# Gated delta-rule attention followed by a routed column FFN

A Trainium2 kernel in raw Bass, and a series of changes to it. Each change is traced through the code, then its result is given.

Five engine programs run side by side and are ordered by hand-placed semaphores, with `Chain` making an engine wait on its own previous instruction. The first phase walks NT = 32 token tiles: the sync engine loads tokens and stores the residual sum, the tensor engine projects and runs the chunked recurrence, and the other engines normalise, decay and solve. It also routes each row and scatters it by expert into `xs_dram`. The second phase takes NM = 80 row tiles in 20 rounds of MQ = 4, with its buffers laid over first-phase ones: the sync engine loads rows and expert weights, the tensor engine transposes and multiplies, the scalar engine applies Gelu, and the vector engine adds and normalises. The pool engine finishes each tile in `z[u]` and adds it to the output by an indirect accumulating transfer, and counting semaphores such as `m_free`, `m_xsb` and `m_v` hand each slot on.

## The inputs

The reference program's inputs, by name, type and shape:

~~~text
L0_attn_x: float32 [4, 2048, 512]
L0_attn_Wq: float32 [512, 512]
L0_attn_Wk: float32 [512, 512]
L0_attn_Wv: float32 [512, 512]
L0_attn_Wg: float32 [512, 512]
L0_attn_Wb: float32 [512, 512]
L0_attn_Wa: float32 [16, 512]
L0_attn_dt_bias: float32 [16]
L0_attn_A_log: float32 [16]
L0_attn_norm_w: float32 [32]
L0_attn_Wo: float32 [512, 512]
L0_attn_bo: float32 [512]
L0_ffn_col_emb: float32 [16, 512]
L0_ffn_gate_w1: float32 [512, 256]
L0_ffn_gate_b1: float32 [256]
L0_ffn_gate_w2: float32 [256, 16]
L0_ffn_gate_b2: float32 [16]
L0_ffn_W_cols: float32 [16, 512, 128]
L0_ffn_b_cols: float32 [16, 128]
L0_ffn_proj_w: float32 [2048, 512]
L0_ffn_proj_b: float32 [512]
L0_ffn_ln_g: float32 [512]
L0_ffn_ln_b: float32 [512]
~~~

## The kernel

This version passes the check below. Parts that the changes do not touch are left out, as marked.

~~~python
import math
from contextlib import ExitStack
import concourse.bass as bass
from concourse import mybir
F32 = mybir.dt.float32
I32 = mybir.dt.int32
U32 = mybir.dt.uint32
ALU = mybir.AluOpType
ACT = mybir.ActivationFunctionType
AX = mybir.AxisListType
B, L, D = 4, 2048, 512
H, DH = 16, 32
P = 128
KD = D // P
HP = P // DH
T = 64
NT = L // T
BL = P // T
TB = B // BL
BT = B * T
C = DH
NC = T // C
CS = C // 2
G = KD * B
NP = 5
E, N = 16, 128
HID = 256
ROWS = B * L
XSW = D + 4
SHARE = ROWS + 2 * P
PADROW = E // 2 * SHARE
MQ = 4
NM = -(-(ROWS // P + E - 1) // MQ) * MQ
RSQRT_GUESS = float(0x5f3759df)
NEG = -1.0e30
WID = [CS - 1 - s for s in range(CS - 1)]
PACKS = [(0, 1, 14), (2, 3, 10), (4, 5, 6), (7, 8, 9, 11, 12, 13)]
ORDER = [s for pack in PACKS for s in pack]
OFF = [G * sum(WID[s] for s in ORDER[:ORDER.index(t)]) for t in range(CS - 1)]
NPAIR = G * sum(WID)
GU = G // 2
NW = 3
TURNS = [("pair", 0, 1, i) for i in range(len(PACKS))] + [
# ... lines 44 to 50 left out
BANK = {use: n % NW for n, use in enumerate(TURNS)}
class Chain:
    def __init__(self, eng, sem):
        self.eng, self.sem, self.n = eng, sem, 0
    def __call__(self, ins, behind=0):
        self.n += 1
        ins.then_inc(self.sem, 1)
        self.eng.wait_ge(self.sem, self.n - behind)
    def restart(self):
        self.eng.sem_inc(self.sem, -self.n)
        self.n = 0
def sandwich_kernel(nc, x, w_in, wa, dt_bias, a_log, norm_w, wo, bo, col_emb, gw1, gb1, gw2, gb2,
                    w_cols, b_cols, proj_w, proj_b, ln_g, ln_b,
                    c_sq, c_sel, c_mask, c_iota, c_pad, c_tok, c_row, c_col, out, xs_dram):
    with ExitStack() as ctx:
        def sb(name, shape, dt=F32):
            return ctx.enter_context(nc.sbuf_tensor(name, shape, dt))
        def ps(name, shape):
            return ctx.enter_context(nc.psum_tensor(name, shape, F32))
        def sem(name):
            return ctx.enter_context(nc.semaphore(name))
# ... lines 72 to 116 left out
        A = [sb(f"A{c}", [P, G, 2, C]) for c in range(NC)]
# ... lines 118 to 121 left out
        S = sb("S", [P, G, DH])
        Sd = sb("Sd", [P, G, DH])
        U = sb("U", [P, G, C])
# ... lines 125 to 133 left out
        oh = sb("oh", [P, TB, E])
        base = sb("base", [P, E])
        slotf = sb("slotf", [P, TB])
        slot = sb("slot", [P, TB], I32)
# ... lines 138 to 147 left out
        ce = qsq[0][0:E, :]
        tabf = A[0][:].rearrange("p g a t -> p (g a t)")[:, 0:6 * P].rearrange("p (n m) -> p n m", n=6)
        vT_flat, beta_flat, eg_flat, dec_flat = (a[:].rearrange("p g t -> p (g t)") for a in (vT, beta, eg, dec))
        kq_flat = kq[:].rearrange("p g c a t -> p (g c a t)")
        sel_flat = sel[:].rearrange("p s l -> p (s l)")
        w_flat = w_sb[:].rearrange("p k n -> p (k n)")
        def side_by_side(flat, at, n, width):
            return [flat[:, at + i * width:at + (i + 1) * width] for i in range(n)]
        wc = [a.rearrange("p (k n) -> p k n", k=KD) for a in side_by_side(w_flat, 0, MQ, D)]
        pw = side_by_side(w_flat, MQ * D, MQ, D)
        pb_sb, lg_sb, lb_sb = side_by_side(w_flat, 2 * MQ * D, 3, D)
        xs = side_by_side(w_flat, (2 * MQ + 3) * D, MQ, XSW)
        pad = w_flat[:, (2 * MQ + 3) * D + MQ * XSW:(2 * MQ + 3) * D + (MQ + 1) * XSW]
        xsb = [a[:, n * D:(n + 1) * D] for a in (vT_flat, beta_flat) for n in range(2)]
        ya = [a[:, n * D:(n + 1) * D] for a in (eg_flat, dec_flat) for n in range(2)]
        z = side_by_side(sel_flat, 0, MQ, D)
        xsT = [a.rearrange("p (k t) -> p k t", k=KD) for a in side_by_side(kq_flat, 0, 2, D)]
        hm = side_by_side(kq_flat, 2 * D, 2, P)
        tb2, tb3 = (a.rearrange("p (e m) -> p e m", e=E) for a in side_by_side(sel_flat, 0, 2, E * P))
        krow = sb("krow", [P, P])
        col = sb("col", [P, 5, E])
        at = 0
        def in_qr(*shape, dt=F32):
            nonlocal at
            n = math.prod(shape)
            a, at = qr[0][:, at:at + n], at + n
            dims = {f"d{i}": d for i, d in enumerate(shape)}
            names = " ".join(dims)
            return a.bitcast(dt).rearrange(f"p ({names}) -> p {names}", **dims)
        tb = in_qr(3, E)
        tab = in_qr(2, P, dt=I32)
        cnt = in_qr(E, dt=I32)
        toki = in_qr(MQ, dt=I32)
        bc = in_qr(MQ)
        wtok = in_qr(MQ, 2)
        mst = in_qr(2, 6)
        ymv = in_qr(MQ, 2)
        yr = in_qr(MQ)
        zmv = in_qr(MQ, 2)
        zr = in_qr(MQ)
        work = [ps(f"work{i}", [P, 512]) for i in range(NW)]
        kkq = ps("kkq", [P, G, 2, C])
        uk = ps("uk", [P, G, C])
        uq = ps("uq", [P, G, C])
        su = ps("su", [P, G, DH])
        kkq_flat = kkq[:].rearrange("p g a t -> p (g a t)")
        m_tp = [w[:] for w in work[0:2]]
        m_hp = [a[:].rearrange("p g t -> p (g t)")[:, 0:P] for a in (uk, uq)]
        m_yp = [kkq_flat[:, n * D:(n + 1) * D] for n in range(2)]
        loaded = sem("loaded")
        dve_step, act_step, pool_step = sem("dve_step"), sem("act_step"), sem("pool_step")
        names = """x_loaded xt_free xres_loaded x1_free x1_ready store_done
            x_norm_ready norm_ready xn_ready xT_full xT_ready alpha_full la_e_ready la_l_ready la_ready lax_ready
            G_full g_copied gT_ready diff_ready dec_ready eg_ready
            qk_full q_sq_ready ss_full q_r_ready qraw_free kq_free kq_ready_pe kq_ready_p
            v_full beta_full gate_full vb_ready beta_ready vb_free gate_ready sg_free
            pair_full pr_copied pr_ready pairs_free kkq_full kkq_free A_ready kt_ready kd_ready kqd_ready
            uk_full uq_free corr_full delT_ready S_ready S_ready_p su_full Sd_ready o_full
            o_sq_ready rms_full o_r_ready ctx_raw o_copied ctx_ready wo_full zn_ready y_ready
            xf_ready xfT_full xfT_ready ss_ready hid_full h_ready logits_full lg_ready sig_ready d_ready e_ready
            oh_ready rank_full slot_ready scat_done
            ce_sq ce_n ce_T base_ready setup_v setup_a table_ready
            m_xs_p m_xsb m_t m_t_free m_xsT m_h m_h_free m_hm m_y m_y_free m_v m_r m_n m_free m_t_done m_wfree m_pad
            """.split()
        s = {n: sem(n) for n in names}
        m_add = [sem(f"m_add{pair}") for pair in range(MQ // 2)]
        m_xs, m_wc = ([sem(f"{n}{u}") for u in range(MQ)] for n in ("m_xs", "m_wc"))
        work_free = [sem(f"work{i}_free") for i in range(NW)]
        def bank(*use):
            return work[BANK[use]][:]
        def bank_free(*use):
            return work_free[BANK[use]]
        def unit(a, hp):
            return a[:, hp * GU:(hp + 1) * GU]
        def flat(a):
            return a.rearrange("p g t -> p (g t)")
        def per_chunk(a):
            return a.rearrange("p (g c t) -> p g c t", g=GU, c=NC)
# ... lines 226 to 229 left out
        loads = [
            (squares[:], c_sq), (sel[:], c_sel), (mask[:], c_mask), (iota[:], c_iota), (tok0[:], c_tok), (krow[:], c_row), (col[:], c_col),
            (w_sb[:], w_in.rearrange("(k p) n -> p k n", p=P)),
            (wa_sb[:], wa.rearrange("(k p) n -> p k n", p=P)),
# ... lines 234 to 240 left out
        ALL = 16 * len(loads)
        @block.sync
        def _(sp):
            for dst, src in loads:
                sp.dma_start(dst, src).then_inc(loaded, 16)
            def load_tokens(i):
                sp.wait_ge(s["xt_free"], 1)
                sp.sem_inc(s["xt_free"], -1)
                for bl in range(BL):
                    sp.dma_start(xt[bl * T:(bl + 1) * T], x_v[bl, bass.ds(i, 1)].rearrange("i t b d -> (i t) b d"))\
                        .then_inc(s["x_loaded"], 16)
            def add_and_store(i):
                sp.wait_ge(s["x1_free"], 1)
                sp.sem_inc(s["x1_free"], -1)
                for bl in range(BL):
                    sp.dma_start(x1[bl * T:(bl + 1) * T], x_v[bl, bass.ds(i, 1)].rearrange("i t b d -> (i t) b d"))\
                        .then_inc(s["xres_loaded"], 16)
                sp.wait_ge(s["x1_ready"], 1)
                sp.sem_inc(s["x1_ready"], -1)
                for bl in range(BL):
                    sp.dma_start(out_v[bl, bass.ds(i, 1)].rearrange("i t b d -> (i t) b d"), x1[bl * T:(bl + 1) * T])\
                        .then_inc(s["store_done"], 16)
                sp.wait_ge(s["store_done"], 16 * BL)
                sp.sem_inc(s["store_done"], -(16 * BL))
            load_tokens(0)
            load_tokens(1)
            with sp.Fori(0, NT - 2) as i:
                load_tokens(i + 2)
                add_and_store(i)
            load_tokens(NT - 1)
            add_and_store(NT - 2)
            add_and_store(NT - 1)
            sp.wait_ge(s["table_ready"], 1)
            sp.sem_inc(s["table_ready"], -1)
            for dst, src in ((pad, c_pad), (pb_sb, proj_b.partition_broadcast(P)), (lg_sb, ln_g.partition_broadcast(P)),
                             (lb_sb, ln_b.partition_broadcast(P))):
                sp.dma_start(dst, src).then_inc(s["m_pad"], 16)
            sp.wait_ge(s["m_pad"], 64)
            sp.sem_inc(s["m_pad"], -64)
            for e in range(E):
                behind = nc.sync.value_load(cnt[0:1, e:e + 1], min_val=0, max_val=PADROW)
                sp.dma_start(xs_dram[bass.ds(behind, P)], pad).then_inc(s["m_pad"], 16)
            sp.dma_start(xs_dram[PADROW:PADROW + P], pad).then_inc(s["m_pad"], 16)
            sp.wait_ge(s["m_pad"], 16 * (E + 1))
            sp.sem_inc(s["m_pad"], -(16 * (E + 1)))
            sp.wait_ge(s["scat_done"], 16 * TB * NT)
            with sp.Fori(0, NM // MQ) as q:
                for u in range(MQ):
                    e_m = nc.sync.value_load(tab[0:1, 0, bass.ds(q * MQ + u, 1)], min_val=0, max_val=E - 1)
                    r_m = nc.sync.value_load(tab[0:1, 1, bass.ds(q * MQ + u, 1)], min_val=0, max_val=PADROW)
                    sp.wait_ge(s["m_free"], 1)
                    sp.sem_inc(s["m_free"], -1)
                    sp.wait_ge(s["m_t_done"], 1)
                    sp.sem_inc(s["m_t_done"], -1)
                    sp.dma_start(xs[u], xs_dram[bass.ds(r_m, P)]).then_inc(m_xs[u], 16)
                    sp.wait_ge(s["m_wfree"], 1)
                    sp.sem_inc(s["m_wfree"], -1)
                    sp.dma_start(wc[u], w_cols[bass.ds(e_m, 1)].rearrange("e (k p) n -> p (e k) n", p=P))\
                        .then_inc(m_wc[u], 16)
                    sp.dma_start(bc[:, u:u + 1], b_cols[bass.ds(e_m, 1)].rearrange("e n o -> (e n) o"))\
                        .then_inc(m_wc[u], 16)
                    sp.dma_start(pw[u], proj_w[bass.ds(e_m, 1)].rearrange("e n d -> (e n) d")).then_inc(m_wc[u], 16)
        @block.tensor
        def _(pe):
            def into(*use):
                pe.wait_ge(bank_free(*use), 1)
                pe.sem_inc(bank_free(*use), -1)
                return bank(*use)
            def project(name, j, hp, half):
                use = (name, hp if name != "qk" else 2 * j + hp)
                w = bank(*use) if half else into(*use)
                hg = 2 * hp + half
                for f in range(KD):
# ... lines 314 to 317 left out
            def squares_sum(n):
                pe.wait_ge(s["q_sq_ready"], 1)
                pe.sem_inc(s["q_sq_ready"], -1)
                w = into("ss", n)
                pe.matmul(w, blk1, qsq[n % 2][:], start=True, stop=True).then_inc(s["ss_full"], 1)
            def turn(name, src, n):
                w = into(name, n)
                for half in range(2):
                    f = 2 * n + half
                    for tb in range(TB):
                        mm = pe.transpose(w[:, half * BT + tb * P:half * BT + (tb + 1) * P], src[:, tb, f * P:(f + 1) * P], ident)
                mm.then_inc(s[name + "_full"], 1)
            def on_tiles(half, full, product):
                for g in range(half * GU, (half + 1) * GU):
                    for h in range(HP):
                        mm = product(g, slice(DH * h, DH * h + DH), slice(DH * h, DH * h + CS))
                if half and full:
                    mm.then_inc(s[full], 1)
            def key_products(c, half):
                if not half:
                    pe.wait_ge(s["kkq_free"], 1)
                    pe.sem_inc(s["kkq_free"], -1)
                on_tiles(half, "kkq_full", lambda g, q, q_half: pe.matmul(
                    kkq[q, g], kq[q, g, c, 0, :], kq[q, g, c].rearrange("p a t -> p (a t)"), start=True, stop=True))
# ... lines 342 to 358 left out
            def first_half_to_u(c, half):
                if not half:
                    pe.wait_ge(s["delT_ready"], 1)
                    pe.sem_inc(s["delT_ready"], -1)
                on_tiles(half, "corr_full", lambda g, q, q_half: pe.matmul(
                    uk[q, g, CS:C], delT[c][q_half, g, :], A[c][q_half, g, 0, CS:C],
                    start=False, stop=True, skip_group_check=True))
            def state_to_outputs(c, half):
                if not half:
                    pe.wait_ge(s["uq_free"], 1)
                    pe.sem_inc(s["uq_free"], -1)
                on_tiles(half, None, lambda g, q, q_half: pe.matmul(
                    uq[q, g], S[q, g, :], kqd[c][q, g, 1, :], start=(g == 0), stop=True, skip_group_check=True))
            def chunk_to_outputs(c, half):
                on_tiles(half, "o_full", lambda g, q, q_half: pe.matmul(
                    uq[q, g], delT[c][q, g, :], A[c][q, g, 1, :], start=False, stop=True, skip_group_check=True))
# ... lines 375 to 382 left out
            def log_alpha(tb):
                w = bank("alpha") if tb else into("alpha")
                for f in range(KD):
                    mm = pe.matmul(w[:, tb * H:(tb + 1) * H], xT[:, f, tb * P:(tb + 1) * P], wa_sb[:, f, :],
                                   start=(f == 0), stop=(f == KD - 1))
                if tb == TB - 1:
                    mm.then_inc(s["alpha_full"], 1)
# ... lines 390 to 398 left out
            def outputs_squares_sum(hp):
                pe.wait_ge(s["o_sq_ready"], 1)
                pe.sem_inc(s["o_sq_ready"], -1)
                w = into("rms", hp)
                pe.matmul(w, blk1, osq[hp], start=True, stop=True).then_inc(s["rms_full"], 1)
            def output_projection(tb):
                w = into("wo", tb)
                for hg in range(KD):
                    mm = pe.matmul(w, flat(ctxT[:, hg * B + tb * BL:hg * B + (tb + 1) * BL, :]), wo_sb[:, hg, :],
                                   start=(hg == 0), stop=(hg == KD - 1))
                mm.then_inc(s["wo_full"], 1)
            def gate_hidden():
                w = into("hid")
                for n in range(HID // P):
                    for f in range(KD):
                        mm = pe.matmul(w[:, n * BT:(n + 1) * BT], gw1_sb[:, f, n * P:(n + 1) * P], xfT[:, f, :],
                                       start=(f == 0), stop=(f == KD - 1))
                mm.then_inc(s["hid_full"], 1)
# ... lines 417 to 430 left out
            def ranks():
# ... lines 432 to 442 left out
                mm.then_inc(s["rank_full"], 1)
            def step(p, chain, after, ahead):
                if chain:
                    spread_pairs(0, 1, 0)
# ... lines 447 to 588 left out
            pe.wait_ge(loaded, ALL)
            pe.wait_ge(s["ce_n"], 1)
            pe.sem_inc(s["ce_n"], -1)
            for k in range(KD):
                mm = pe.transpose(work[0][:, k * E:(k + 1) * E], ce[:, k * P:(k + 1) * P], ident[0:E, 0:E])
            mm.then_inc(s["ce_T"], 1)
            step(1, False, False, True)
            step(0, True, False, True)
# ... lines 597 to 601 left out
            with pe.Fori(0, NM // MQ):
                def turn_rows(u):
                    pe.wait_ge(m_xs[u], 16)
                    pe.sem_inc(m_xs[u], -16)
                    pe.sem_inc(s["m_xs_p"], 1)
                    pe.wait_ge(s["m_t_free"], 1)
                    pe.sem_inc(s["m_t_free"], -1)
                    for f in range(KD):
                        mm = pe.transpose(m_tp[u % 2][:, f * P:(f + 1) * P], xs[u][:, f * P:(f + 1) * P], ident)
                    mm.then_inc(s["m_t"], 1)
                def neurons(u):
                    pe.wait_ge(m_wc[u], 48)
                    pe.sem_inc(m_wc[u], -48)
                    pe.wait_ge(s["m_xsT"], 1)
                    pe.sem_inc(s["m_xsT"], -1)
                    pe.wait_ge(s["m_h_free"], 1)
                    pe.sem_inc(s["m_h_free"], -1)
                    for f in range(KD):
                        mm = pe.matmul(m_hp[u % 2], wc[u][:, f, :], xsT[u % 2][:, f, :],
                                       start=(f == 0), stop=(f == KD - 1))
                    mm.then_inc(s["m_h"], 1)
                def columns_result(u):
                    pe.wait_ge(s["m_hm"], 1)
                    pe.sem_inc(s["m_hm"], -1)
                    pe.wait_ge(s["m_y_free"], 1)
                    pe.sem_inc(s["m_y_free"], -1)
                    pe.matmul(m_yp[u % 2], hm[u % 2], pw[u], start=True, stop=True).then_inc(s["m_y"], 1)
                for stage, u in ((turn_rows, 0), (turn_rows, 1), (neurons, 0), (neurons, 1), (turn_rows, 2), (columns_result, 0),
                                 (turn_rows, 3), (columns_result, 1), (neurons, 2), (neurons, 3), (columns_result, 2),
# ... lines 631 to 633 left out
        def _(act):
            link = Chain(act, act_step)
            def load_ln_exp():
                nc.scalar.preload_act_table_set("natural_log_exp_and_others")
            def norm_tokens(dst, src, r, nm, ready):
                for tb in range(TB):
                    link(nc.scalar.activation(dst[:, tb, 0:D], src[:, tb, :], ACT.Identity,
                                              scale=r[:, tb:tb + 1], bias=nm[:, tb:tb + 1]))
                    act.sem_inc(ready, 1)
# ... lines 643 to 652 left out
            def copy_outputs(c):
                act.wait_ge(s["o_full"], 1)
                act.sem_inc(s["o_full"], -1)
                link(nc.scalar.activation(oT[:, :, c * C:(c + 1) * C], uq[:], ACT.Copy))
                act.sem_inc(s["uq_free"], 1)
            def copy_turned(name, dst, ready, n):
                act.wait_ge(s[name + "_full"], 1)
                act.sem_inc(s[name + "_full"], -1)
                link(nc.scalar.activation(dst[:, 2 * n:2 * n + 2, :].rearrange("p k t -> p (k t)"), bank(name, n), ACT.Copy))
                act.sem_inc(bank_free(name, n), 1)
                act.sem_inc(ready, 1)
# ... lines 664 to 690 left out
            def pair_decays(hp):
                act.wait_ge(s["diff_ready"], 1)
                act.sem_inc(s["diff_ready"], -1)
                link(nc.scalar.activation(flat(unit(dec, hp)), flat(unit(dec, hp)), ACT.Exp))
                act.sem_inc(s["dec_ready"], 1)
            def square_outputs(hp):
                nc.scalar.activation(osq[hp], flat(unit(oT, hp)), ACT.Square).then_inc(s["o_sq_ready"], 1)
            def inverse_rms(hp):
                r = qr[hp][:]
                act.wait_ge(s["rms_full"], 1)
                act.sem_inc(s["rms_full"], -1)
                link(nc.scalar.activation(r, bank("rms", hp), ACT.Ln, scale=1.0 / DH, bias=eps6[:]))
                act.sem_inc(bank_free("rms", hp), 1)
                nc.scalar.activation(r, r, ACT.Exp, scale=-0.5).then_inc(s["o_r_ready"], 1)
            def sigmoid(name, hp, dst):
                act.wait_ge(s[name + "_full"], 1)
                act.sem_inc(s[name + "_full"], -1)
                return nc.scalar.activation(dst, bank(name, hp), ACT.Sigmoid)
            def copy_values(hp):
                act.wait_ge(s["v_full"], 1)
                act.sem_inc(s["v_full"], -1)
                link(nc.scalar.activation(flat(unit(vT, hp)), bank("v", hp), ACT.Copy))
                act.sem_inc(bank_free("v", hp), 1)
            def step(p, chain, after, ahead):
                if ahead:
                    act.wait_ge(s["x_norm_ready"], 1)
# ... lines 717 to 765 left out
                def next_gate(hp):
                    act.wait_ge(s["sg_free"], 1)
                    act.sem_inc(s["sg_free"], -1)
                    link(sigmoid("gate", hp, sg[:]))
                    act.sem_inc(s["gate_ready"], 1)
# ... lines 771 to 782 left out
                def next_beta(hp):
                    link(sigmoid("beta", hp, flat(unit(beta, hp))))
                    act.sem_inc(bank_free("beta", hp), 1)
                    act.sem_inc(s["beta_ready"], 1)
# ... lines 787 to 820 left out
            load_ln_exp()
            act.wait_ge(s["setup_v"], 1)
            act.sem_inc(s["setup_v"], -1)
            link(nc.scalar.activation(neg_a[:], neg_a[:], ACT.Exp))
            act.sem_inc(s["setup_a"], 1)
            link(nc.scalar.activation(junk[0:E, 0, :], ce, ACT.Square, accum_out=ce_s[:, 0:1]))
            act.sem_inc(s["ce_sq"], 1)
            link.restart()
            step(1, False, False, True)
            step(0, True, False, True)
            with act.Fori(0, NT // 2 - 1):
                step(1, True, True, True)
                step(0, True, True, True)
            step(1, True, True, False)
            step(0, False, True, False)
            with act.Fori(0, NM // MQ):
                def copy_turned_rows(u):
                    act.wait_ge(s["m_t"], 1)
                    act.sem_inc(s["m_t"], -1)
                    act.sem_inc(s["m_t_done"], 1)
                    link(nc.scalar.activation(xsT[u % 2].rearrange("p k t -> p (k t)"), m_tp[u % 2], ACT.Copy))
                    act.sem_inc(s["m_t_free"], 1)
                    act.sem_inc(s["m_xsT"], 1)
                def activate(u):
                    act.wait_ge(s["m_h"], 1)
                    act.sem_inc(s["m_h"], -1)
                    link(nc.scalar.activation(hm[u % 2], m_hp[u % 2], ACT.Gelu, bias=bc[:, u:u + 1]))
                    act.sem_inc(s["m_h_free"], 1)
                    act.sem_inc(s["m_hm"], 1)
                for stage, u in ((copy_turned_rows, 0), (copy_turned_rows, 1), (activate, 0), (activate, 1),
                                 (copy_turned_rows, 2), (copy_turned_rows, 3), (activate, 2), (activate, 3)):
                    stage(u)
                link.restart()
        @block.gpsimd
        def _(pool):
            link = Chain(pool, pool_step)
            def decay_state(p, c):
                pool.wait_ge(s["S_ready_p"], 1)
                pool.sem_inc(s["S_ready_p"], -1)
                nc.gpsimd.tensor_tensor(Sd[:], S[:], eg_end[p][:, :, c:c + 1].to_broadcast([P, G, DH]), ALU.mult)\
                    .then_inc(s["Sd_ready"], 1)
            def decay_k_and_q(c):
                link(nc.gpsimd.tensor_tensor(kqd[c][:], kq[:, :, c], eg[:, :, c * C:(c + 1) * C].unsqueeze(2).to_broadcast([P, G, 2, C]),
                                             ALU.mult))
                pool.sem_inc(s["kqd_ready"], 1)
            def pairs_times_beta(c, j):
                pool.wait_ge(s["pr_copied"], 1)
                pool.sem_inc(s["pr_copied"], -1)
                for t0 in range(CS - 1):
                    a = pairs[j][:, OFF[t0]:OFF[t0] + G * WID[t0]].rearrange("p (g t) -> p g t", g=G)
                    t = c * C + j * CS + t0 + 1
                    ins = nc.gpsimd.tensor_tensor(a, a, beta[:, :, t:t + WID[t0]], ALU.mult)
                ins.then_inc(s["pr_ready"], 1)
            def step(p, chain, after, ahead, added):
                if chain:
                    decay_state(p, 0)
# ... lines 877 to 885 left out
                if ahead:
                    pool.wait_ge(s["la_ready"], 1)
                    pool.sem_inc(s["la_ready"], -1)
                    nc.gpsimd.tensor_copy(lax, la[:].unsqueeze(3).to_broadcast([P, TB, H, DH])).then_inc(s["lax_ready"], 1)
                if after:
                    for hp in range(2):
# ... lines 892 to 927 left out
                if after:
                    pool.wait_ge(s["slot_ready"], 1)
                    pool.sem_inc(s["slot_ready"], -1)
                    for tb in range(TB):
                        nc.gpsimd.indirect_dma_start(
                            xs_dram, bass.IndirectOffsetOnAxis(ap=slot[:, tb:tb + 1].bitcast(U32), axis=0),
                            xfw[:, tb, :], None).then_inc(s["scat_done"], 16)
                    pool.wait_ge(s["scat_done"], added)
                link.restart()
            pool.wait_ge(loaded, ALL)
            link(nc.gpsimd.memset(minus_half[:], -0.5))
            link(nc.gpsimd.memset(S[:], 0.0))
            pool.sem_inc(s["S_ready"], 1)
            link(nc.gpsimd.memset(base[:], 0.0))
            pool.sem_inc(s["base_ready"], 1)
            for n in ("xt_free", "x1_free", "kkq_free", "uq_free", "sg_free", "S_ready_p"):
                pool.sem_inc(s[n], 1)
# ... lines 945 to 949 left out
            ROW = 16 * TB
            step(1, False, False, True, None)
            step(0, True, False, True, None)
            with pool.Fori(0, NT // 2 - 1) as i:
                step(1, True, True, True, i * (2 * ROW) + ROW)
                step(0, True, True, True, i * (2 * ROW) + 2 * ROW)
            step(1, True, True, False, (NT - 1) * ROW)
            step(0, False, True, False, NT * ROW)
            def add_bias(u):
                pool.wait_ge(s["m_xs_p"], 1)
                pool.sem_inc(s["m_xs_p"], -1)
                link(nc.gpsimd.tensor_copy(wtok[:, u, :], xs[u][:, D:D + 2]))
                link(nc.gpsimd.tensor_tensor(xsb[u], xs[u][:, 0:D], pb_sb, ALU.add))
                pool.sem_inc(s["m_xsb"], 1)
                pool.sem_inc(s["m_free"], 1)
            def inverse_std(r, mv, pair, added=None):
                two = slice(2 * pair, 2 * pair + 2)
                link(nc.gpsimd.tensor_scalar(r[:, two], mv[:, two, 1], 1e-5, None, ALU.add))
                if added is not None:
                    pool.wait_ge(m_add[pair], added)
                link(nc.gpsimd.tensor_tensor(r[:, two], r[:, two], minus_half[:].to_broadcast([P, 2]), ALU.pow))
            def four_tiles(last, added):
                for pair in range(MQ // 2):
                    pool.wait_ge(s["m_v"], 1)
                    pool.sem_inc(s["m_v"], -1)
                    inverse_std(yr, ymv, pair)
                    pool.sem_inc(s["m_r"], 1)
                for pair in range(MQ // 2):
                    tiles = (2 * pair, 2 * pair + 1)
                    pool.wait_ge(s["m_n"], 1)
                    pool.sem_inc(s["m_n"], -1)
                    inverse_std(zr, zmv, pair, added)
                    link(nc.gpsimd.tensor_copy(toki[:, tiles[0]:tiles[1] + 1], wtok[:, tiles[0]:tiles[1] + 1, 1]))
                    for u in tiles:
                        link(nc.gpsimd.tensor_scalar(z[u], ya[u], zmv[:, u, 0:1], zr[:, u:u + 1], ALU.subtract, ALU.mult))
                        nc.gpsimd.indirect_dma_start(
                            out_rows, bass.IndirectOffsetOnAxis(ap=toki[:, u:u + 1].bitcast(U32), axis=0), z[u], None,
                            bounds_check=ROWS - 1, oob_is_err=False, compute_op=ALU.add).then_inc(m_add[pair], 16)
                    if not last:
                        for u in tiles:
                            add_bias(u)
                link.restart()
            for u in range(MQ):
                add_bias(u)
            four_tiles(False, None)
            with pool.Fori(0, NM // MQ - 2) as q:
                four_tiles(False, q * 32 + 32)
            four_tiles(True, (NM // MQ - 1) * 32)
            for pair in range(MQ // 2):
                pool.wait_ge(m_add[pair], NM // MQ * 32)
        @block.vector
        def _(dve):
            link = Chain(dve, dve_step)
            v = nc.vector
            turns = (slice(0, G // 2), slice(G // 2, G))
            def rsqrt(r, var, t):
                link(v.tensor_scalar(r.bitcast(I32), var.bitcast(I32), -0.5, RSQRT_GUESS, ALU.mult, ALU.add))
                for _ in range(3):
                    link(v.tensor_tensor(t, r, r, ALU.mult))
                    link(v.scalar_tensor_tensor(t, t, -0.5, var, ALU.mult, ALU.mult))
                    link(v.scalar_tensor_tensor(r, t, 1.5, r, ALU.add, ALU.mult))
            def token_stats(src, tb):
                link(v.bn_stats(stats[:, tb, :], src[:, tb, :]))
                link(v.bn_aggr(mv[:, tb, :], stats[:, tb, :]))
            def token_norm(r, nm, ready):
                link(v.tensor_scalar(ve[:], mv[:, :, 1], 1e-5, None, ALU.add))
                rsqrt(r[:], ve[:], nt1[:])
                link(v.scalar_tensor_tensor(nm[:], mv[:, :, 0], -1.0, r[:], ALU.mult, ALU.mult))
                dve.sem_inc(ready, 1)
            def next_tokens_norm():
                dve.wait_ge(s["x_loaded"], 16 * BL)
                dve.sem_inc(s["x_loaded"], -(16 * BL))
                for tb in range(TB):
                    token_stats(xt, tb)
                token_norm(x_rstd, x_nmr, s["x_norm_ready"])
            def decay_products(c):
                dve.wait_ge(s["kkq_full"], 1)
                dve.sem_inc(s["kkq_full"], -1)
                link(v.tensor_tensor(A[c][:], kkq[:], dec[:, :, c * C:(c + 1) * C].unsqueeze(2).to_broadcast([P, G, 2, C]), ALU.mult))
                dve.sem_inc(s["kkq_free"], 1)
                dve.sem_inc(s["A_ready"], 1)
            def solve_half(c, j):
                h = slice(j * CS, (j + 1) * CS)
                th = slice(c * C + j * CS, c * C + (j + 1) * CS)
                for g in turns:
                    link(v.tensor_tensor(Ut[:, g], vT[:, g, th], uk[:, g, h], ALU.subtract), behind=1)
                for g in turns:
                    link(v.tensor_tensor(U[:, g, h], Ut[:, g], beta[:, g, th], ALU.mult), behind=1)
                dve.wait_ge(s["pr_ready"], 1)
                dve.sem_inc(s["pr_ready"], -1)
                if (c, j) == (NC - 1, 1):
                    dve.wait_ge(dve_step, link.n)
                    dve.sem_inc(s["vb_free"], 1)
                for t0 in range(CS - 1):
# ... lines 1044 to 1048 left out
                    for g in turns:
                        link(v.tensor_tensor(U[:, g, at + 1:at + 1 + n], U[:, g, at + 1:at + 1 + n], Ut[:, g, 0:n],
                                             ALU.subtract), behind=1)
                dve.wait_ge(dve_step, link.n)
                dve.sem_inc(s["pairs_free"], 1)
                link(v.transpose(delT[c][:], U[:]))
# ... lines 1055 to 1087 left out
            def normed_outputs(hp):
                dve.wait_ge(s["o_r_ready"], 1)
                dve.sem_inc(s["o_r_ready"], -1)
                link(v.scalar_tensor_tensor(flat(unit(ctxT, hp)), flat(unit(oT, hp)), nw[:], qr[hp][:], ALU.mult, ALU.mult))
                dve.sem_inc(s["ctx_raw"], 1)
                dve.sem_inc(s["o_copied"], 1)
# ... lines 1094 to 1120 left out
            def rows_of_tokens():
# ... lines 1122 to 1133 left out
                dve.sem_inc(s["slot_ready"], 1)
            def step(p, chain, after, ahead):
                if chain:
                    dve.wait_ge(s["vb_ready"], 1)
# ... lines 1138 to 1220 left out
            link(v.memset(lnq[:], -0.5 * math.log(DH)))
            dve.sem_inc(s["setup_v"], 1)
            dve.wait_ge(s["setup_a"], 1)
            dve.sem_inc(s["setup_a"], -1)
            link(v.tensor_scalar(neg_a[:], neg_a[:], -1.0, None, ALU.mult))
            dve.wait_ge(s["ce_sq"], 1)
            dve.sem_inc(s["ce_sq"], -1)
            link(v.tensor_scalar(ce_s[:, 1:2], ce_s[:, 0:1], 1e-24, None, ALU.max))
            rsqrt(ce_s[:, 2:3], ce_s[:, 1:2], ce_s[:, 3:4])
            link(v.tensor_scalar(ce, ce, ce_s[:, 2:3], None, ALU.mult))
            dve.sem_inc(s["ce_n"], 1)
            dve.wait_ge(s["ce_T"], 1)
            dve.sem_inc(s["ce_T"], -1)
            link(v.tensor_copy(ceT[:].rearrange("p k e -> p (k e)"), work[0][:, 0:KD * E]))
            dve.wait_ge(s["base_ready"], 1)
            dve.sem_inc(s["base_ready"], -1)
            link(v.tensor_copy(tokf[:], tok0[:]))
            next_tokens_norm()
            link.restart()
            step(1, False, False, True)
            step(0, True, False, True)
            with dve.Fori(0, NT // 2 - 1):
                step(1, True, True, True)
                step(0, True, True, True)
            step(1, True, True, False)
            step(0, False, True, False)
            link(v.tensor_tensor(tb[:, 2, :], base[:], col[:, 1, :], ALU.mult))
            link(v.tensor_tensor(cnt, tb[:, 2, :], col[:, 2, :], ALU.add))
            link(v.tensor_scalar(tabf[:, 0, :], krow[:], float(P), None, ALU.mult))
            link(v.tensor_tensor(tb2[:], base[:].unsqueeze(2).to_broadcast([P, E, P]),
                                 tabf[:, 0, :].unsqueeze(1).to_broadcast([P, E, P]), ALU.is_gt))
            link(v.tensor_reduce(tb[:, 0, :], tb2[:], AX.X, ALU.add))
            link(v.tensor_copy(tb[:, 1, :], tb[:, 0, :]))
            for e in range(1, E):
                link(v.tensor_tensor(tb[:, 1, e:e + 1], tb[:, 1, e:e + 1], tb[:, 1, e - 1:e], ALU.add))
            link(v.tensor_tensor(tb2[:], tb[:, 1, :].unsqueeze(2).to_broadcast([P, E, P]),
                                 krow[:].unsqueeze(1).to_broadcast([P, E, P]), ALU.is_le))
            link(v.tensor_reduce(tabf[:, 1, :], tb2[:].rearrange("p e m -> p m e"), AX.X, ALU.add))
            for n, step in ((2, tb[:, 0, :]), (3, col[:, 3, :]), (4, col[:, 4, :])):
                link(v.tensor_tensor(tb3[:], tb2[:], step.unsqueeze(2).to_broadcast([P, E, P]), ALU.mult))
                link(v.tensor_reduce(tabf[:, n, :], tb3[:].rearrange("p e m -> p m e"), AX.X, ALU.add))
            link(v.tensor_tensor(tabf[:, 2, :], krow[:], tabf[:, 2, :], ALU.subtract))
            link(v.tensor_scalar(tabf[:, 4, :], tabf[:, 4, :], 1.0, float(P), ALU.add, ALU.mult))
            link(v.tensor_tensor(tabf[:, 4, :], tabf[:, 4, :], tabf[:, 2, :], ALU.mult))
            link(v.tensor_tensor(tab[:, 1, :], tabf[:, 3, :], tabf[:, 4, :], ALU.add))
            link(v.tensor_scalar(tab[:, 0, :], tabf[:, 1, :], float(E - 1), None, ALU.min))
            dve.sem_inc(s["table_ready"], 1)
            for n, free in (("m_free", MQ), ("m_t_done", MQ), ("m_wfree", MQ), ("m_t_free", 2), ("m_h_free", 2), ("m_y_free", 2)):
                dve.sem_inc(s[n], free)
            link.restart()
            with dve.Fori(0, NM // MQ):
                def row_stats(mv, u):
                    link(v.bn_stats(mst[:, u % 2], ya[u]))
                    link(v.bn_aggr(mv[:, u], mst[:, u % 2]))
                for pair in range(MQ // 2):
                    for u in (2 * pair, 2 * pair + 1):
                        dve.wait_ge(s["m_xsb"], 1)
                        dve.sem_inc(s["m_xsb"], -1)
                        dve.wait_ge(s["m_y"], 1)
                        dve.sem_inc(s["m_y"], -1)
                        dve.sem_inc(s["m_wfree"], 1)
                        link(v.scalar_tensor_tensor(ya[u], m_yp[u % 2], wtok[:, u, 0:1], xsb[u], ALU.mult, ALU.add))
                        dve.sem_inc(s["m_y_free"], 1)
                        row_stats(ymv, u)
                    dve.sem_inc(s["m_v"], 1)
                for pair in range(MQ // 2):
                    dve.wait_ge(s["m_r"], 1)
                    dve.sem_inc(s["m_r"], -1)
                    for u in (2 * pair, 2 * pair + 1):
                        link(v.scalar_tensor_tensor(ya[u], ya[u], ymv[:, u, 0:1], lg_sb, ALU.subtract, ALU.mult))
                        link(v.scalar_tensor_tensor(ya[u], ya[u], yr[:, u:u + 1], lb_sb, ALU.mult, ALU.add))
                        row_stats(zmv, u)
                    dve.sem_inc(s["m_n"], 1)
                link.restart()
def column_rows():
    import numpy as np
    e = np.arange(E)
    front, sign = e // 2 * SHARE, 1 - 2 * (e % 2)
    first = np.where(e % 2, front + SHARE - 1, front)
    behind = np.where(e % 2, first + 1 - P, first)
    return np.stack([first, sign, behind, np.diff(behind, append=PADROW), np.diff(sign, append=0)])
def constants():
    import numpy as np
    p = np.arange(P)
    same = (p[:, None] // DH) == (p[None, :] // DH)
    squares = np.stack([np.eye(P), same, same & (p[:, None] <= p[None, :]), p[:, None] < p[None, :],
                        np.ones((P, P))], axis=1)
    sel = same[:, None, :] & ((p % DH)[:, None] == np.arange(C)[None, :])[:, :, None]
    mask = np.where(np.arange(C)[None, :] >= (p % DH)[:, None], 0.0, NEG)
    iota = np.broadcast_to(np.arange(E), (P, E))
    pad = np.zeros((P, XSW))
    pad[:, D + 1] = 2 * ROWS
    tok = (np.arange(TB)[None, :] * BL + p[:, None] // T) * L + p[:, None] % T
    row = np.broadcast_to(p, (P, P))
    col = np.broadcast_to(column_rows(), (P, 5, E))
    return {n: np.ascontiguousarray(a, dtype=np.float32) for n, a in
            dict(c_sq=squares, c_sel=sel, c_mask=mask, c_iota=iota, c_pad=pad, c_tok=tok, c_row=row, c_col=col).items()}
def kernel(**inputs):
# ... lines 1319 to 1322 left out
    laid = {
# ... lines 1324 to 1327 left out
        "gw1": a["ffn_gate_w1"], "gb1": a["ffn_gate_b1"].reshape(HID // P, P).T, "gw2": a["ffn_gate_w2"], "gb2": a["ffn_gate_b2"],
        "w_cols": a["ffn_W_cols"], "b_cols": a["ffn_b_cols"][:, :, None], "proj_w": a["ffn_proj_w"].reshape(E, N, D),
        "proj_b": a["ffn_proj_b"], "ln_g": a["ffn_ln_g"], "ln_b": a["ffn_ln_b"], **constants(),
    }
    nc = bacc.Bacc("TRN2", target_bir_lowering=False, num_devices=1)
    arrays, args = {}, {}
    for name, v in laid.items():
        arrays[f"in_{name}"] = v = np.ascontiguousarray(v)
        args[name] = nc.dram_tensor(f"in_{name}", v.shape, mybir.dt.from_np(v.dtype), kind="ExternalInput").ap()
    out = nc.dram_tensor("out", (B, L, D), F32, kind="ExternalOutput").ap()
    xs_dram = nc.dram_tensor("xs_rows", (PADROW + P, XSW), F32, kind="Internal").ap()
# ... lines 1339 to 1341 left out
~~~

## The check

Each version is built for the chip and then run in the instruction-level simulator with its race detector on. The run must end, and the outputs must be finite and agree with the reference within bounds. A version can fail by a data race (a PSUM bank conflict among them), a semaphore race, a deadlock, NaN or inf, wrong values, a read of memory that it has not written, or a refusal by the build. The simulator fills memory that was never written with NaN and refuses most reads of bytes that still belong to an earlier tile.

## Change 1, to the kernel above

~~~diff
--- before.py
+++ after.py
@@ -207,10 +207,9 @@
             xf_ready xfT_full xfT_ready ss_ready hid_full h_ready logits_full lg_ready sig_ready d_ready e_ready
             oh_ready rank_full slot_ready scat_done
             ce_sq ce_n ce_T base_ready setup_v setup_a table_ready
-            m_xs_p m_xsb m_t m_t_free m_xsT m_h m_h_free m_hm m_y m_y_free m_v m_r m_n m_free m_t_done m_wfree m_pad
+            m_xs_p m_xsb m_t m_t_free m_xsT m_h m_h_free m_hm m_y m_y_free m_v m_r m_n m_free m_t_done m_wfree m_add m_pad
             """.split()
         s = {n: sem(n) for n in names}
-        m_add = [sem(f"m_add{pair}") for pair in range(MQ // 2)]
         m_xs, m_wc = ([sem(f"{n}{u}") for u in range(MQ)] for n in ("m_xs", "m_wc"))
         work_free = [sem(f"work{i}_free") for i in range(NW)]
         def bank(*use):
@@ -966,7 +965,7 @@
                 two = slice(2 * pair, 2 * pair + 2)
                 link(nc.gpsimd.tensor_scalar(r[:, two], mv[:, two, 1], 1e-5, None, ALU.add))
                 if added is not None:
-                    pool.wait_ge(m_add[pair], added)
+                    pool.wait_ge(s["m_add"], added)
                 link(nc.gpsimd.tensor_tensor(r[:, two], r[:, two], minus_half[:].to_broadcast([P, 2]), ALU.pow))
             def four_tiles(last, added):
                 for pair in range(MQ // 2):
@@ -984,7 +983,7 @@
                         link(nc.gpsimd.tensor_scalar(z[u], ya[u], zmv[:, u, 0:1], zr[:, u:u + 1], ALU.subtract, ALU.mult))
                         nc.gpsimd.indirect_dma_start(
                             out_rows, bass.IndirectOffsetOnAxis(ap=toki[:, u:u + 1].bitcast(U32), axis=0), z[u], None,
-                            bounds_check=ROWS - 1, oob_is_err=False, compute_op=ALU.add).then_inc(m_add[pair], 16)
+                            bounds_check=ROWS - 1, oob_is_err=False, compute_op=ALU.add).then_inc(s["m_add"], 16)
                     if not last:
                         for u in tiles:
                             add_bias(u)
@@ -993,10 +992,9 @@
                 add_bias(u)
             four_tiles(False, None)
             with pool.Fori(0, NM // MQ - 2) as q:
-                four_tiles(False, q * 32 + 32)
-            four_tiles(True, (NM // MQ - 1) * 32)
-            for pair in range(MQ // 2):
-                pool.wait_ge(m_add[pair], NM // MQ * 32)
+                four_tiles(False, q * (16 * MQ) + 16 * MQ)
+            four_tiles(True, (NM // MQ - 1) * (16 * MQ))
+            pool.wait_ge(s["m_add"], 16 * NM)
         @block.vector
         def _(dve):
             link = Chain(dve, dve_step)
~~~

The per-pair semaphores in the list `m_add` become one semaphore `s["m_add"]`, and its waits count the adds of all `MQ` tiles of a round. Two things are to be checked: whether the wait in `inverse_std` for each pair proves that the last round's adds from that pair's `z` and `toki` have landed, and whether the totals in `four_tiles` and the final wait equal the increments issued.

The diff shows every use of `s["m_add"]`: one raise of 16 per add, and two waits. A round of `four_tiles` issues two adds per pair, four in all, so a round is worth 64. Counting rounds from 0, `added` is `None` in round 0, `q * (16 * MQ) + 16 * MQ` in the 18 loop passes and 19 * 64 = 1216 in the last, which is 64r for round r. When pair 0 waits in round r, exactly 64r increments have been issued. The wait therefore passes only after every earlier add has landed.

Pair 1 asks for the same 64r after pair 0 has issued two more adds, so up to 64r + 32 may have arrived. The pool engine has already passed pair 0's wait, when no newer add existed, so pair 1's adds of the last round were proved landed there. `z[2]`, `z[3]` and their `toki` columns are free.

The final wait asks for `16 * NM` = 1280. The 20 rounds issue 20 * 64 = 1280, so it covers every add.

Verdict: it passes the check.

Result: the version passed the check.

## Change 2, on top of change 1

~~~diff
--- before.py
+++ after.py
@@ -977,7 +977,7 @@
                     tiles = (2 * pair, 2 * pair + 1)
                     pool.wait_ge(s["m_n"], 1)
                     pool.sem_inc(s["m_n"], -1)
-                    inverse_std(zr, zmv, pair, added)
+                    inverse_std(zr, zmv, pair, None if added is None else added - 32 + 32 * pair)
                     link(nc.gpsimd.tensor_copy(toki[:, tiles[0]:tiles[1] + 1], wtok[:, tiles[0]:tiles[1] + 1, 1]))
                     for u in tiles:
                         link(nc.gpsimd.tensor_scalar(z[u], ya[u], zmv[:, u, 0:1], zr[:, u:u + 1], ALU.subtract, ALU.mult))
~~~

The wait on `s["m_add"]` before a pair's `z` and `toki` are rewritten now asks for `added - 32 + 32 * pair` in place of `added`. Two things are to be checked: whether for pair 0 that count is reached only when that pair's own two adds of the last round have landed, and whether pair 1's count excludes the adds pair 0 has just issued.

Round 0 passes `added` as `None`, so the pool engine issues pair 0's two adds and pair 1's two adds with no wait on `s["m_add"]` between them. That is 64 increments outstanding on one semaphore. In the first loop pass `added` is 64, and pair 0 asks for 64 - 32 + 0 = 32.

The Trainium skill, under "DMA: Bandwidth & Descriptors", states that a transfer's engines finish independently and that increments of a later transfer sharing the semaphore can fill an earlier one's count. Any 32 of the 64 satisfy the wait. Pair 1's two adds can supply part of them while pair 0's are still reading `z[0]` and `z[1]`, which the pool engine then rewrites. The wait can be met by either pair's adds, which is a semaphore race and a real hazard on the chip.

Pair 1 asks for 64 after pair 0 has issued two more adds, 96 in all, so the new ones can stand in for its own. That second fault comes later in the same pass; pair 0's wait is met first.

Verdict: it fails with a semaphore race.

Result: the version failed with a semaphore race.

~~~text
SemaphoreRace: Pool (I-7360) waits for semaphore $208 m_add >= 32, which can be met by Pool (I-7275) (incremented it to 16), Pool (I-7280) (incremented it to 32) and also by Pool (I-7309) (incremented it to 48), Pool (I-7314) (incremented it to 64): on hardware the wait may pass after either.
~~~

## Change 3, to the kernel above

This one passes the check and is taken as given; a later change starts from it.

~~~diff
--- before.py
+++ after.py
@@ -185,6 +185,7 @@
         yr = in_qr(MQ)
         zmv = in_qr(MQ, 2)
         zr = in_qr(MQ)
+        znm = in_qr(MQ)
         work = [ps(f"work{i}", [P, 512]) for i in range(NW)]
         kkq = ps("kkq", [P, G, 2, C])
         uk = ps("uk", [P, G, C])
@@ -207,7 +208,7 @@
             xf_ready xfT_full xfT_ready ss_ready hid_full h_ready logits_full lg_ready sig_ready d_ready e_ready
             oh_ready rank_full slot_ready scat_done
             ce_sq ce_n ce_T base_ready setup_v setup_a table_ready
-            m_xs_p m_xsb m_t m_t_free m_xsT m_h m_h_free m_hm m_y m_y_free m_v m_r m_n m_free m_t_done m_wfree m_pad
+            m_xs_p m_xsb m_t m_t_free m_xsT m_h m_h_free m_hm m_y m_y_free m_v m_r m_n m_ya_free m_free m_t_done m_wfree m_pad
             """.split()
         s = {n: sem(n) for n in names}
         m_add = [sem(f"m_add{pair}") for pair in range(MQ // 2)]
~~~

## Change 4, on top of change 3

~~~diff
--- before.py
+++ after.py
@@ -158,7 +158,7 @@
         pb_sb, lg_sb, lb_sb = side_by_side(w_flat, 2 * MQ * D, 3, D)
         xs = side_by_side(w_flat, (2 * MQ + 3) * D, MQ, XSW)
         pad = w_flat[:, (2 * MQ + 3) * D + MQ * XSW:(2 * MQ + 3) * D + (MQ + 1) * XSW]
-        xsb = [a[:, n * D:(n + 1) * D] for a in (vT_flat, beta_flat) for n in range(2)]
+        xsb = side_by_side(vT_flat, 0, 2, D)
         ya = [a[:, n * D:(n + 1) * D] for a in (eg_flat, dec_flat) for n in range(2)]
         z = side_by_side(sel_flat, 0, MQ, D)
         xsT = [a.rearrange("p (k t) -> p k t", k=KD) for a in side_by_side(kq_flat, 0, 2, D)]
@@ -180,6 +180,7 @@
         toki = in_qr(MQ, dt=I32)
         bc = in_qr(MQ)
         wtok = in_qr(MQ, 2)
+        token = in_qr(MQ)
         mst = in_qr(2, 6)
         ymv = in_qr(MQ, 2)
         yr = in_qr(MQ)
@@ -960,9 +961,10 @@
                 pool.wait_ge(s["m_xs_p"], 1)
                 pool.sem_inc(s["m_xs_p"], -1)
                 link(nc.gpsimd.tensor_copy(wtok[:, u, :], xs[u][:, D:D + 2]))
-                link(nc.gpsimd.tensor_tensor(xsb[u], xs[u][:, 0:D], pb_sb, ALU.add))
+                if u < 2:
+                    link(nc.gpsimd.tensor_tensor(xsb[u], xs[u][:, 0:D], pb_sb, ALU.add))
+                    pool.sem_inc(s["m_free"], 1)
                 pool.sem_inc(s["m_xsb"], 1)
-                pool.sem_inc(s["m_free"], 1)
             def inverse_std(r, mv, pair, added=None):
                 two = slice(2 * pair, 2 * pair + 2)
                 link(nc.gpsimd.tensor_scalar(r[:, two], mv[:, two, 1], 1e-5, None, ALU.add))
@@ -975,20 +977,25 @@
                     pool.sem_inc(s["m_v"], -1)
                     inverse_std(yr, ymv, pair)
                     pool.sem_inc(s["m_r"], 1)
+                link(nc.gpsimd.tensor_copy(token[:], wtok[:, :, 1]))
+                if not last:
+                    for u in range(MQ):
+                        add_bias(u)
                 for pair in range(MQ // 2):
                     tiles = (2 * pair, 2 * pair + 1)
                     pool.wait_ge(s["m_n"], 1)
                     pool.sem_inc(s["m_n"], -1)
                     inverse_std(zr, zmv, pair, added)
-                    link(nc.gpsimd.tensor_copy(toki[:, tiles[0]:tiles[1] + 1], wtok[:, tiles[0]:tiles[1] + 1, 1]))
+                    two = slice(2 * pair, 2 * pair + 2)
+                    link(nc.gpsimd.tensor_scalar(znm[:, two], zmv[:, two, 0], -1.0, None, ALU.mult))
+                    link(nc.gpsimd.tensor_tensor(znm[:, two], znm[:, two], zr[:, two], ALU.mult))
+                    link(nc.gpsimd.tensor_copy(toki[:, tiles[0]:tiles[1] + 1], token[:, tiles[0]:tiles[1] + 1]))
                     for u in tiles:
-                        link(nc.gpsimd.tensor_scalar(z[u], ya[u], zmv[:, u, 0:1], zr[:, u:u + 1], ALU.subtract, ALU.mult))
+                        link(nc.gpsimd.tensor_scalar(z[u], ya[u], zr[:, u:u + 1], znm[:, u:u + 1], ALU.mult, ALU.add))
+                        pool.sem_inc(s["m_ya_free"], 1)
                         nc.gpsimd.indirect_dma_start(
                             out_rows, bass.IndirectOffsetOnAxis(ap=toki[:, u:u + 1].bitcast(U32), axis=0), z[u], None,
                             bounds_check=ROWS - 1, oob_is_err=False, compute_op=ALU.add).then_inc(m_add[pair], 16)
-                    if not last:
-                        for u in tiles:
-                            add_bias(u)
                 link.restart()
             for u in range(MQ):
                 add_bias(u)
@@ -1266,31 +1273,46 @@
             link(v.tensor_tensor(tab[:, 1, :], tabf[:, 3, :], tabf[:, 4, :], ALU.add))
             link(v.tensor_scalar(tab[:, 0, :], tabf[:, 1, :], float(E - 1), None, ALU.min))
             dve.sem_inc(s["table_ready"], 1)
-            for n, free in (("m_free", MQ), ("m_t_done", MQ), ("m_wfree", MQ), ("m_t_free", 2), ("m_h_free", 2), ("m_y_free", 2)):
+            for n, free in (("m_free", MQ), ("m_t_done", MQ), ("m_ya_free", MQ), ("m_wfree", MQ), ("m_t_free", 2), ("m_h_free", 2), ("m_y_free", 2)):
                 dve.sem_inc(s[n], free)
             link.restart()
             with dve.Fori(0, NM // MQ):
-                def row_stats(mv, u):
-                    link(v.bn_stats(mst[:, u % 2], ya[u]))
-                    link(v.bn_aggr(mv[:, u], mst[:, u % 2]))
+                def row_stats(mv, tiles):
+                    for u in tiles:
+                        link(v.bn_stats(mst[:, u % 2], ya[u]), behind=1)
+                    for u in tiles:
+                        link(v.bn_aggr(mv[:, u], mst[:, u % 2]), behind=1)
                 for pair in range(MQ // 2):
-                    for u in (2 * pair, 2 * pair + 1):
+                    tiles = (2 * pair, 2 * pair + 1)
+                    for u in tiles:
                         dve.wait_ge(s["m_xsb"], 1)
                         dve.sem_inc(s["m_xsb"], -1)
                         dve.wait_ge(s["m_y"], 1)
                         dve.sem_inc(s["m_y"], -1)
                         dve.sem_inc(s["m_wfree"], 1)
-                        link(v.scalar_tensor_tensor(ya[u], m_yp[u % 2], wtok[:, u, 0:1], xsb[u], ALU.mult, ALU.add))
+                        dve.wait_ge(s["m_ya_free"], 1)
+                        dve.sem_inc(s["m_ya_free"], -1)
+                        link(v.scalar_tensor_tensor(ya[u], m_yp[u % 2], wtok[:, u, 0:1], xs[u][:, 0:D] if pair else xsb[u],
+                                                    ALU.mult, ALU.add))
                         dve.sem_inc(s["m_y_free"], 1)
-                        row_stats(ymv, u)
+                        if pair:
+                            dve.sem_inc(s["m_free"], 1)
+                    if pair:
+                        for u in tiles:
+                            link(v.tensor_tensor(ya[u], ya[u], pb_sb, ALU.add), behind=1)
+                    row_stats(ymv, tiles)
+                    dve.wait_ge(dve_step, link.n)
                     dve.sem_inc(s["m_v"], 1)
                 for pair in range(MQ // 2):
+                    tiles = (2 * pair, 2 * pair + 1)
                     dve.wait_ge(s["m_r"], 1)
                     dve.sem_inc(s["m_r"], -1)
-                    for u in (2 * pair, 2 * pair + 1):
-                        link(v.scalar_tensor_tensor(ya[u], ya[u], ymv[:, u, 0:1], lg_sb, ALU.subtract, ALU.mult))
-                        link(v.scalar_tensor_tensor(ya[u], ya[u], yr[:, u:u + 1], lb_sb, ALU.mult, ALU.add))
-                        row_stats(zmv, u)
+                    for u in tiles:
+                        link(v.scalar_tensor_tensor(ya[u], ya[u], ymv[:, u, 0:1], lg_sb, ALU.subtract, ALU.mult), behind=1)
+                    for u in tiles:
+                        link(v.scalar_tensor_tensor(ya[u], ya[u], yr[:, u:u + 1], lb_sb, ALU.mult, ALU.add), behind=1)
+                    row_stats(zmv, tiles)
+                    dve.wait_ge(dve_step, link.n)
                     dve.sem_inc(s["m_n"], 1)
                 link.restart()
 def column_rows():
~~~

Tiles 2 and 3 take their rows from `xs` directly, the next round's `add_bias` calls move ahead of `m_n`, `m_ya_free` guards `ya`, and vector links overlap with `behind=1`. Two things are to be checked: whether the early `add_bias` calls can finish without later pool work and overwrite only consumed `wtok` and `xsb`, and whether each `ya` and `mst` slot is complete before its next reader starts.

`four_tiles` takes `m_v` twice before it calls `add_bias`. The vector engine raises each `m_v` after a pair's reads of `wtok[:, u, 0:1]` and of `xsb[u]` or `xs[u]`, so all four tiles are consumed, and `token` keeps column 1 of `wtok`. The calls wait for the next round's `m_xs_p`. Its four loads use `m_free` raised in order by the `add_bias(0)` and `add_bias(1)` that took this round's rows, made before this `four_tiles`, and by this round's vector reads of `xs[2]` and `xs[3]`. `turn_rows(3)` stands behind `columns_result(0)`, whose `m_y_free` came from this round's reads. None of this needs the pool work on `z` that follows, and `m_r` is already raised.

`m_ya_free` starts at 4 and then rises once per tile after the link on `z[u]`, so the next round overwrites `ya[u]` only after that read. The vector queue is strict FIFO, and `behind=1` leaves only the newest instruction unfinished. The two tiles alternate, so between two uses of one `ya[u]` or `mst[:, u % 2]` stands the other tile's instruction. `dve.wait_ge(dve_step, link.n)` completes the pair before `m_v` or `m_n` and before `mst` is reused.

Verdict: it passes the check.

Result: the version passed the check.

## Change 5, on top of change 4

~~~diff
--- before.py
+++ after.py
@@ -835,6 +835,7 @@
                 step(0, True, True, True)
             step(1, True, True, False)
             step(0, False, True, False)
+            nc.scalar.preload_act_table_set("gelu_and_others")
             with act.Fori(0, NM // MQ):
                 def copy_turned_rows(u):
                     act.wait_ge(s["m_t"], 1)
@@ -1273,7 +1274,7 @@
             link(v.tensor_tensor(tab[:, 1, :], tabf[:, 3, :], tabf[:, 4, :], ALU.add))
             link(v.tensor_scalar(tab[:, 0, :], tabf[:, 1, :], float(E - 1), None, ALU.min))
             dve.sem_inc(s["table_ready"], 1)
-            for n, free in (("m_free", MQ), ("m_t_done", MQ), ("m_ya_free", MQ), ("m_wfree", MQ), ("m_t_free", 2), ("m_h_free", 2), ("m_y_free", 2)):
+            for n, free in (("m_free", MQ), ("m_t_done", MQ), ("m_wfree", MQ), ("m_t_free", 2), ("m_h_free", 2), ("m_y_free", 2)):
                 dve.sem_inc(s[n], free)
             link.restart()
             with dve.Fori(0, NM // MQ):
~~~

The scalar engine preloads `gelu_and_others` before its last loop, and the vector engine no longer gives `m_ya_free` its starting count of `MQ`. Two things are to be checked: whether the set `gelu_and_others` serves every activation in that loop, and whether the first round's waits on `m_ya_free` can be met by increments that do not themselves depend on those waits.

The scalar engine's last loop runs `ACT.Copy` in `copy_turned_rows` and `ACT.Gelu` in `activate`. The Trainium skill, under "ScalarE: Activation LUTs", gives gelu as the anchor of `gelu_and_others` and says that copy is in every set. Both activations are served.

`m_ya_free` now starts at 0. Its one remaining raise is `pool.sem_inc(s["m_ya_free"], 1)`, which follows the link on `z[u]` in `four_tiles`. Its taker is `dve.wait_ge(s["m_ya_free"], 1)`, which stands before the first write of `ya[u]`. In round 0 the vector engine takes `m_xsb` and `m_y` for tile 0, raises `m_wfree`, and stops at that wait with the count 0.

The pool engine finishes its four opening `add_bias` calls and enters `four_tiles(False, None)`. Its first act there is to wait for `m_v`, which the vector engine raises only after both tiles of pair 0. It must take `m_v` twice and `m_n` once before `z[0]` yields the first `m_ya_free`. Vector waits for pool and pool waits for vector, each at 0 and needing 1: a deadlock.

Verdict: it deadlocks.

Result: the version deadlocked.

~~~text
DeadlockException: Deadlock detected!
simulate(): machine quiescent with 5 timeline(s) still parked — deadlock:
  Core 0: DVE waits for PL, PL waits for DVE.
  The program has branches, so an instruction said to be still to come may never run.
  Core 0: DVE is stuck at I-11135 (EventSemaphore, just before kernel.py:1296): m_ya_free (Sem205) is 0 and must be >= 1. PL I-7300 (EventSemaphore, just before kernel.py:997) would add 1, but comes 33 instructions after I-7245, where PL is stuck; 11 more instructions would add to it.
  Core 0: PL is stuck at I-7245 (EventSemaphore, just before kernel.py:971): m_v (Sem202) is 0 and must be >= 1. DVE I-11158 (EventSemaphore, just after kernel.py:1285) would add 1, but comes 13 instructions after I-11135, where DVE is stuck; 1 more instruction would add to it.
[cut]
~~~

## Change 6, on top of change 4

~~~diff
--- before.py
+++ after.py
@@ -835,6 +835,7 @@
                 step(0, True, True, True)
             step(1, True, True, False)
             step(0, False, True, False)
+            nc.scalar.preload_act_table_set("gelu_and_others")
             with act.Fori(0, NM // MQ):
                 def copy_turned_rows(u):
                     act.wait_ge(s["m_t"], 1)
@@ -996,6 +997,9 @@
                         nc.gpsimd.indirect_dma_start(
                             out_rows, bass.IndirectOffsetOnAxis(ap=toki[:, u:u + 1].bitcast(U32), axis=0), z[u], None,
                             bounds_check=ROWS - 1, oob_is_err=False, compute_op=ALU.add).then_inc(m_add[pair], 16)
+                    if not last:
+                        for u in tiles:
+                            add_bias(u)
                 link.restart()
             for u in range(MQ):
                 add_bias(u)
~~~

The scalar engine preloads `gelu_and_others` before its last loop, and `four_tiles` calls `add_bias` for a pair's tiles after their adds, besides the calls ahead of `m_n`. Two things are to be checked: whether `m_xs_p` is raised as often as `add_bias` takes it, and whether each `add_bias` overwrites `wtok` and `xsb` only after the vector engine has read the values they hold.

`add_bias` now runs eight times in each round but the last, while the tensor engine raises `m_xs_p` once per tile, four a round. The four opening calls and round 0's eight need 12, so round 0 already consumes round 2's tiles. This shortage would park the pool engine in later rounds.

The extra `add_bias(2)` of round 0 rewrites `wtok[:, 2, :]` with round 2's rows, and it waits for no vector read of round 1's value. An earlier fault lies in `m_free`, which `add_bias` raises for `u < 2`.

Counts 1 to 4 are the start, 5 to 8 belong to round 0, and 9 and 10 come from the early calls for round 1. The 11th, which admits round 2's load of `xs[2]`, should follow the vector read of `xs[2]` in round 1. Now the extra `add_bias(0)` raises it before round 0's `z[2]` is made. The vector read needs the seventh `m_ya_free`, raised only after `z[2]`. The load into `w_sb` goes out with nothing ordering it against that read: a data race.

Verdict: it fails with a data race.

Result: the version failed with a data race.

~~~text
RaceCondition: Single-core race (core 0)
READ(w_sb) without proper synchronization with prior op WRITE(w_sb) that updates None to 16, but this READ only waited on None >= 0 since its last clear or decrement (32 increments before that are not counted). The prior op is SDMA packets on HWDGE queue of SP (qSPDynamicHW) engines 0,1,2,3,4,5,6,7,8,9,10,11,12,13,14,15 (#277 on engine 0).
Prior Instruction I-530 :  SP DMACopy out=[dt.float32@w_sb_set+6664:[[10240, 128], [1, 516]], R64[SP_bcreg0_lo:SP_bcreg0_hi]] in=[dt.float32@xs_rows_set:R[SP_tmp_528][[516, 128], [1, 516]], R64[SP_bcreg0_lo:SP_bcreg0_hi]] queue=qSPDynamicHW mode=Copy oob_is_err=True cce_op=AluOpType.bypass single_packet=False ant_dge_precooked=True  update:S[m_xs2]+=16
[cut]
~~~

## Change 7, on top of change 1

~~~diff
--- before.py
+++ after.py
@@ -961,11 +961,9 @@
                 link(nc.gpsimd.tensor_tensor(xsb[u], xs[u][:, 0:D], pb_sb, ALU.add))
                 pool.sem_inc(s["m_xsb"], 1)
                 pool.sem_inc(s["m_free"], 1)
-            def inverse_std(r, mv, pair, added=None):
+            def inverse_std(r, mv, pair):
                 two = slice(2 * pair, 2 * pair + 2)
                 link(nc.gpsimd.tensor_scalar(r[:, two], mv[:, two, 1], 1e-5, None, ALU.add))
-                if added is not None:
-                    pool.wait_ge(s["m_add"], added)
                 link(nc.gpsimd.tensor_tensor(r[:, two], r[:, two], minus_half[:].to_broadcast([P, 2]), ALU.pow))
             def four_tiles(last, added):
                 for pair in range(MQ // 2):
@@ -975,10 +973,12 @@
                     pool.sem_inc(s["m_r"], 1)
                 for pair in range(MQ // 2):
                     tiles = (2 * pair, 2 * pair + 1)
+                    if added is not None:
+                        pool.wait_ge(s["m_add"], added - 32 + 32 * pair)
+                    link(nc.gpsimd.tensor_copy(toki[:, tiles[0]:tiles[1] + 1], wtok[:, tiles[0]:tiles[1] + 1, 1]))
                     pool.wait_ge(s["m_n"], 1)
                     pool.sem_inc(s["m_n"], -1)
-                    inverse_std(zr, zmv, pair, added)
-                    link(nc.gpsimd.tensor_copy(toki[:, tiles[0]:tiles[1] + 1], wtok[:, tiles[0]:tiles[1] + 1, 1]))
+                    inverse_std(zr, zmv, pair)
                     for u in tiles:
                         link(nc.gpsimd.tensor_scalar(z[u], ya[u], zmv[:, u, 0:1], zr[:, u:u + 1], ALU.subtract, ALU.mult))
                         nc.gpsimd.indirect_dma_start(
~~~

The wait on `s["m_add"]` leaves `inverse_std`, asks for `added - 32 + 32 * pair`, and stands with the `toki` copy ahead of the `m_n` wait. Two things are to be checked: whether that count proves that the pair's own last adds have finished with `toki` and `z`, and whether `wtok` already holds this round's tokens for the pair when `toki` is copied.

Every add raises `s["m_add"]` by 16. Round 0 has `added` as `None`, so it issues pair 0's two adds and pair 1's two with no wait on that semaphore between them, 64 increments in all. In the first loop pass `added` is 64, and pair 0 now waits for 64 - 32 = 32 before its `toki` copy. The Trainium skill, under "DMA: Bandwidth & Descriptors", states that a transfer's engines finish independently and that transfers sharing a semaphore fill each other's counts. The 32 can come in part from pair 1's adds, with pair 0's transfers still reading `z[0]` and `z[1]`. The count does not identify the pair, so this is a semaphore race and a hazard on the chip too.

`wtok` itself is in order. The previous `four_tiles`, or the opening calls for round 0, wrote this round's tokens in `add_bias(u)`, and the next `add_bias(u)` follows this pair's adds, so the early copy reads the right column.

Pair 1's wait for 64 comes after pair 0 has issued two more adds, 96 in all, and is ambiguous in the same way. It follows pair 0's wait, which is met first.

Verdict: it fails with a semaphore race.

Result: the version failed with a semaphore race.

~~~text
SemaphoreRace: Pool (I-7356) waits for semaphore $208 m_add >= 32, which can be met by Pool (I-7275) (incremented it to 16), Pool (I-7280) (incremented it to 32) and also by Pool (I-7309) (incremented it to 48), Pool (I-7314) (incremented it to 64): on hardware the wait may pass after either.
~~~
